# A change to a kernel

A Trainium2 kernel in raw Bass. Each change is traced through the code before it is run; then its result is given, and at the end why.

## The inputs

From the reference program:

~~~python
kernel_name = 'mk_flamingo_gated_d4_seqx_r8_870fe3'
~~~

The reference program's inputs, by name, type and shape:

~~~text
x: float32 [64, 128, 128]
ctx_1024: float32 [64, 120, 128]
mask_1x1xSxS2_ik1: int32 [1, 1, 128, 120]
g_xattn: float32 [4]
g_ffn: float32 [4]
L0_xattn_Wq: float32 [8, 8]
L0_xattn_Wk: float32 [8, 8]
L0_xattn_Wv: float32 [8, 8]
L0_xattn_Wo: float32 [128, 128]
L0_xattn_bo: float32 [128]
L0_ffn_rW1: float32 [64, 128]
L0_ffn_rb1: float32 [64]
L0_ffn_ln_g: float32 [64]
L0_ffn_ln_b: float32 [64]
L0_ffn_rW2: float32 [8, 64]
L0_ffn_rb2: float32 [8]
L0_ffn_qW: float32 [8, 128, 128]
L0_ffn_qb: float32 [8, 128]
L0_ffn_kW: float32 [8, 128, 128]
L0_ffn_kb: float32 [8, 128]
L0_ffn_vW: float32 [8, 128, 128]
L0_ffn_vb: float32 [8, 128]
L0_ffn_oW: float32 [8, 128, 128]
L0_ffn_ob: float32 [8, 128]
L1_xattn_W_out: float32 [128, 128]
L1_ffn_gate_w: float32 [128, 32]
L1_ffn_gate_b: float32 [32]
L1_ffn_w1: float32 [32, 128, 512]
L1_ffn_b1: float32 [32, 512]
L1_ffn_w2: float32 [32, 512, 128]
L1_ffn_b2: float32 [32, 128]
L2_xattn_Wq: float32 [128, 128]
L2_xattn_Wk: float32 [128, 128]
L2_xattn_Wv: float32 [128, 128]
L2_xattn_Wo: float32 [128, 128]
L2_ffn_gate_w: float32 [128, 8]
L2_ffn_w1: float32 [8, 128, 512]
L2_ffn_w2: float32 [8, 512, 128]
L3_xattn_w_sim: float32 [384]
L3_xattn_b_sim: float32 [1]
L3_xattn_W_qv: float32 [512, 128]
L3_xattn_b_qv: float32 [128]
L3_ffn_Win: float32 [128, 64]
L3_ffn_bin_: float32 [64]
L3_ffn_W1: float32 [64, 16]
L3_ffn_b1: float32 [64, 16]
L3_ffn_W2: float32 [64, 16]
L3_ffn_b2: float32 [64]
L3_ffn_Wout: float32 [64, 128]
L3_ffn_bout: float32 [128]
~~~

## The kernel

This version passes the check below. Parts that the changes do not touch are left out, as marked.

~~~python
from contextlib import ExitStack
import concourse.bass as bass
from concourse import mybir
F32 = mybir.dt.float32
F16 = mybir.dt.float16
BF16 = mybir.dt.bfloat16
U32 = mybir.dt.uint32
ALU = mybir.AluOpType
ACT = mybir.ActivationFunctionType
AX = mybir.AxisListType
P = 128
B = 64
S = 128
D = 128
NC = 120
T = B * S
HEADS = 16
HD = D // HEADS
E0 = 8
E1, F1, CAP = 32, 512, 615
ROWS1 = -(-CAP // P) * P
E2, F2 = 8, 512
M3, I3 = 64, 16
EPS = 1e-5
# ... lines 25 to 31 stand in the diff
STAGES = ('x0', 'f0', 'x1', 'f1', 'x2', 'f2', 'x3', 'f3')
class Core:
    def __init__(self, nc, ctx):
        self.nc, self.ctx, self.names, self.numbers = nc, ctx, {}, set()
        sb = self.sb
        self.x = sb("x", [P, B, D])
        self.xnT = sb("xnT", [P, B * S])
        self.ctxT = sb("ctxT", [P, B * NC])
        self.ident = sb("ident", [P, P])
        self.ident_bf = sb("ident_bf", [P, P], BF16)
# ... lines 42 to 44 left out
    def sb(self, name, shape, dt=F32, ctx=None):
        return (ctx or self.ctx).enter_context(self.nc.sbuf_tensor(self.unique(name), shape, dt))
# ... lines 47 to 58 left out
def load_inputs(nc, core, inp):
# ... lines 60 to 62 left out
    with ExitStack() as ctx:
        cbuf = [core.sb(f"cbuf{i}", [NC, GB, D], ctx=ctx) for i in range(2)]
        gates = core.sb("gates", [P, 8], ctx=ctx)
        pc = [core.ps(f"pc{i}", [P, GB * NC], ctx) for i in range(2)]
        s_x, s_g, s_zero, s_ident = (core.sem(n, ctx) for n in ("li_x", "li_g", "li_zero", "li_ident"))
        s_ctx = [core.sem(f"li_ctx{i}", ctx) for i in range(2)]
        s_tr, s_out = (core.sem(n, ctx) for n in ("li_tr", "li_out"))
        with nc.Block() as block:
# ... lines 71 to 85 left out
            def _(pool):
# ... lines 87 to 91 left out
                pool.tensor_copy(core.ident_bf[:, :], ident[:, :]).then_inc(s_ident, 1)
# ... lines 93 to 106 left out
            def _(act):
# ... lines 108 to 110 left out
                with act.Fori(0, steps // 2) as it:
                    for par in range(2):
                        g = it * 2 + par
                        act.wait_ge(s_tr, g + 3)
                        act.activation(core.ctxT[:, bass.ds(g * (GB * NC), GB * NC)], pc[par][:, :],
                                       ACT.Copy).then_inc(s_out, 1)
                act.wait_ge(s_out, steps + 2)
def layernorm_transpose(nc, core, name):
# ... lines 119 to 122 left out
    N, PER = B // PARTS, steps // PARTS
    with ExitStack() as ctx:
# ... lines 125 to 130 left out
        s_st, s_ar, s_std, s_rstd, s_xn_dve, s_xn_act, s_tr, s_out = (
            core.sem(f"{name}_{n}", ctx) for n in ("st", "ar", "std", "rstd", "xn_dve", "xn_act", "tr", "out"))
        with nc.Block() as block:
            @block.vector
            def _(dve):
                def moments(part):
                    cols = bass.ds(part * N, N)
                    for j in range(N):
                        dve.bn_stats(stats[:, part * N + j, :], x[:, part * N + j, :]).then_inc(s_st, 1)
                    dve.wait_ge(s_st, part * N + N)
# ... lines 141 to 144 left out
                    dve.tensor_tensor(t[2], stats[:, cols, 2], stats[:, cols, 5], ALU.add).then_inc(s_ar, 1)
                    dve.wait_ge(s_ar, part * 7 + 3)
                    dve.tensor_scalar(core.mean[:, cols], t[0], 0.5, None, ALU.mult).then_inc(s_ar, 1)
                    dve.scalar_tensor_tensor(t[1], t[1], 0.25, t[1], ALU.mult, ALU.mult).then_inc(s_ar, 1)
                    dve.tensor_scalar(t[2], t[2], 1.0 / D, EPS, ALU.mult, ALU.add).then_inc(s_ar, 1)
                    dve.wait_ge(s_ar, part * 7 + 6)
                    dve.tensor_tensor(t[0], t[1], t[2], ALU.add).then_inc(s_ar, 1)
                def invert(part):
                    cols = bass.ds(part * N, N)
                    dve.wait_ge(s_std, part + 1)
                    dve.reciprocal(core.rstd[:, cols], std[:, cols]).then_inc(s_rstd, 1)
                    dve.wait_ge(s_rstd, part * 5 + 1)
                    r, t = core.rstd[:, cols], tmp[1][:, cols]
                    dve.scalar_tensor_tensor(t, r, -0.5, r, ALU.mult, ALU.mult).then_inc(s_rstd, 1)
                    dve.wait_ge(s_rstd, part * 5 + 2)
                    dve.tensor_tensor(t, t, tmp[0][:, cols], ALU.mult).then_inc(s_rstd, 1)
                    dve.wait_ge(s_rstd, part * 5 + 3)
                    dve.scalar_tensor_tensor(r, t, 1.5, r, ALU.add, ALU.mult).then_inc(s_rstd, 1)
                    dve.wait_ge(s_rstd, part * 5 + 4)
                    dve.scalar_tensor_tensor(shift[:, cols], core.mean[:, cols], -1.0, r, ALU.mult,
                                             ALU.mult).then_inc(s_rstd, 1)
                    dve.wait_ge(s_rstd, part * 5 + 5)
# ... lines 167 to 196 left out
            def _(act):
                def root(part):
                    act.wait_ge(s_ar, part * 7 + 7)
                    cols = bass.ds(part * N, N)
                    act.activation(std[:, cols], tmp[0][:, cols], ACT.Sqrt).then_inc(s_std, 1)
                def take(g, par):
                    act.wait_ge(s_tr, g + 3)
                    act.activation(core.xnT[:, bass.ds(g * (GB * S), GB * S)], pT[par][:, :],
                                   ACT.Copy).then_inc(s_out, 1)
                def apply(part):
                    act.wait_ge(s_rstd, part * 5 + 5)
                    for k in range(PER):
                        g = part * PER + k
# ... lines 210 to 220 left out
                with act.Fori(1, PARTS - 1) as part:
                    root(part + 1)
                    apply(part)
# ... lines 224 to 226 left out
def store_output(nc, core, out):
    with ExitStack() as ctx:
        s_st = core.sem("so_store", ctx)
        with nc.Block() as block:
            @block.sync
            def _(sp):
                ov = out.rearrange("b s d -> s b d")
                for g in range(4):
                    sp.dma_start(ov[:, 16 * g:16 * g + 16, :], core.x[:, 16 * g:16 * g + 16, :]).then_inc(s_st, 16)
                sp.wait_ge(s_st, 64)
def head_attention(nc, core, name, wq, wk, wv, wo, scale, bias=None, mask=None, ctx_keys=True, experts=1,
                   gate=None, coef=None, sigmoid=False):
# ... lines 239 to 245 stand in the diff
    with ExitStack() as ctx:
        def sb(n, shape, dt=F32):
            return core.sb(f"{name}_{n}", shape, dt, ctx)
        def sem(n):
# ... lines 250 to 252 left out
        xs = [sb(f"xs{i}", [D, 2 * S]) for i in range(2)]
        kvs = [sb(f"kvs{i}", [D, 2 * NC]) for i in range(2)] if ctx_keys else xs
        q_half = sb("q_half", [P, 2, 2 * S], F16)
        k_half = sb("k_half", [P, 2, 2 * NK], F16)
# ... lines 257 to 266 stand in the diff
            sums = sb("sums", [P, S])
            recip = sb("recip", [P, S])
            is_sum = sb("is_sum", [P, 2])
            sum_last = sb("sum_last", [P, 32])
            o_norm = sb("o_norm", [P, 2 * S])
            spread = sb("spread", [P, 2, P])
        if mask is not None:
            maskraw = sb("maskraw", [P, NC], mybir.dt.int32)
            maskneg = sb("maskneg", [P, NC], BF16)
            ones_row = sb("ones_row", [1, NC], BF16)
            maxrow = [sb(f"maxrow{i}", [1, HEADS, S], BF16) for i in range(2)]
        if bias is not None:
            b_q, b_k, b_v = sb("b_q", [P, 1]), sb("b_k", [P, 1]), sb("b_v", [P, 2])
        k_dram = nc.dram_tensor(f"{name}_k_dram", (2, TERMS, P, 2 * NK), F16, kind="Internal").ap()
        q_dram = nc.dram_tensor(f"{name}_q_dram", (2, TERMS, P, 2 * S), F16, kind="Internal").ap()
        ps_misc = core.ps(f"{name}_ps_misc", [P, 512], ctx)
        ps_o = core.ps(f"{name}_ps_o", [P, 512], ctx)
        ps_sum = core.ps(f"{name}_ps_sum", [P, 512], ctx)
        ps_s = [core.ps(f"{name}_ps_s{i}", [P, 512], ctx) for i in range(2)]
        ps_st = [core.ps(f"{name}_ps_st{i}", [P, 512], ctx) for i in range(3)]
        ps_qk = ps_s[0]
        ps_v, ps_mt, ps_out = ps_misc[:, 0:256], ps_misc[0:HEADS, 256:384], ps_misc[:, 384:512]
        s_init, s_w, s_xs, s_qk, s_qhi, s_khi, s_qlo, s_klo = (
            sem(n) for n in ("init", "w", "xs", "qk", "qhi", "khi", "qlo", "klo"))
        s_stack = [sem(f"stack{i}") for i in range(2)]
        s_pv, s_v, s_score, s_max, s_mt, s_neg, s_negd, s_st, s_prob = (
            sem(n) for n in ("pv", "v", "score", "max", "mt", "neg", "negd", "st", "prob"))
        s_bounce, s_sumc = sem("bounce"), sem("sumc")
        s_av, s_o, s_sum, s_rec, s_norm, s_out, s_upd = (
# ... lines 296 to 302 stand in the diff
        s_fold, s_wo, s_wo_in, s_turn = sem("fold"), sem("wo"), sem("wo_in"), sem("turn")
        s_mask, s_pad, s_qke = sem("mask"), sem("pad"), sem("qke")
        s_set = sem("set")
        INIT = 1 + 32 * softmax + 16 * (mask is not None)
        FREE = (s_sumc, s_bounce, s_qlo, s_klo, s_pv, s_v, s_max, s_mt, s_neg, s_negd, s_st, s_prob, s_av, s_o, s_rec, s_norm,
                s_out, s_upd)
# ... lines 309 to 330 left out
        with nc.Block() as block:
            @block.sync
            def _(sp):
                for s in FREE:
                    sp.sem_inc(s, AHEAD[id(s)])
                if softmax:
                    sp.dma_start(spread[:, :, :], core.inp["spread"]).then_inc(s_init, 16)
                    sp.dma_start(is_sum[:, :], core.inp["is_sum"]).then_inc(s_init, 16)
                if mask is not None:
                    sp.dma_start(maskraw[:, :], mask).then_inc(s_init, 16)
                def stack_pair(pr, par):
                    sp.wait_ge(s_qlo, cnt(s_qlo, pr + 1))
                    sp.wait_ge(s_klo, cnt(s_klo, pr + 1))
                    sp.dma_start(k_dram[par, 0:2].rearrange("a p n -> p a n"), k_half[:, :, :]).then_inc(s_bounce, 16)
                    sp.dma_start(k_dram[par, 2], k_half[:, 0, :]).then_inc(s_bounce, 16)
                    sp.dma_start(q_dram[par, 1:3].rearrange("a p n -> p a n"), q_half[:, :, :]).then_inc(s_bounce, 16)
# ... lines 347 to 358 stand in the diff
                            sp.wait_ge(s, cnt(s, e * n))
                            sp.sem_inc(s_turn, 1)
                    for w, d in ((w_q, wq), (w_k, wk), (w_v, wv)):
                        sp.dma_start(w[:, :], d[bass.ds(e, 1), :, :].rearrange("a i o -> (a i) o")).then_inc(s_w, 16)
# ... lines 363 to 366 left out
                    sp.wait_ge(s_upd, cnt(s_upd, e * U))
# ... lines 368 to 373 left out
                def slot(u, pr, kp, k, j, scores, soft, values, output, next_pair, e):
                    par, i = j // 2, j % 2
                    if i == 0 and next_pair:
                        stack_pair(pr + 1, 1 - par)
                steps(sp, slot, first)
            @block.gpsimd
            def _(pool):
                clears = [(zeros[:, :], 0.0)]
# ... lines 382 to 388 stand in the diff
                    clears.append((ones_row[:, :], 1.0))
                for n, (dst, value) in enumerate(clears):
                    pool.memset(dst, value).then_inc(s_set, 1)
                    pool.wait_ge(s_set, n + 1)
                pool.sem_inc(s_init, 1)
                def copy_pair(pr, kp, par):
                    pool.wait_ge(s_pv, cnt(s_pv, pr - 1))
                    todo = [(xs, core.xnT, 2 * S)] + ([(kvs, core.ctxT, 2 * NC)] if ctx_keys else [])
                    for dst, src, n in todo:
                        if isinstance(kp, int):
                            pool.tensor_tensor(dst[par][:, :], src[:, kp * n:(kp + 1) * n], zeros[:, 0:n],
                                               ALU.add).then_inc(s_xs, 1)
                        else:
                            pool.tensor_copy(dst[par][:, :], src[:, bass.ds(kp * n, n)]).then_inc(s_xs, 1)
# ... lines 403 to 409 left out
                def make_half(pr, n, src, half, made, low):
                    if n == 0:
                        pool.wait_ge(s_qke, pr * 2 + 2)
                        pool.wait_ge(s_bounce, cnt(s_bounce, pr * 64))
                    pool.tensor_tensor(half[:, 0, :], src[:, :], zeros[:, 0:src.shape[1]], ALU.add).then_inc(made, 1)
                    pool.wait_ge(made, pr + 1)
                    pool.tensor_tensor(half[:, 1, :], src[:, :], half[:, 0, :], ALU.subtract).then_inc(low, 1)
                def slot(u, pr, kp, k, j, scores, soft, values, output, next_pair, e):
                    if j % 2 == 0 and next_pair == 2:
                        copy_pair(pr + 2, kp + 2, j // 2)
                    if j % 2 == 1 and next_pair == 2:
# ... lines 421 to 425 left out
            def _(pe):
                def project_qk(pr, par, u=None):
                    pe.wait_ge(s_xs, (pr + 1) * n_xs)
                    if u is not None and softmax:
                        pe.wait_ge(s_max, cnt(s_max, u * 4 + 3))
                    pe.wait_ge(s_qlo, cnt(s_qlo, pr))
                    pe.wait_ge(s_klo, cnt(s_klo, pr))
                    pe.matmul(ps_qk[:, 0:2 * S], w_q[:, :], xs[par][:, :], start=True, stop=True)
                    pe.matmul(ps_qk[:, 256:256 + 2 * NK], w_k[:, :], kvs[par][:, :], start=True,
                              stop=True).then_inc(s_qk, 1)
                def transpose_maxima(u, pr, i, j):
                    pe.wait_ge(s_v, cnt(s_v, pr * 2 + 2 * i))
                    pe.wait_ge(s_upd, cnt(s_upd, u - 3))
                    pe.wait_ge(s_max, cnt(s_max, u * 4))
                    pe.transpose(ps_mt, rowmax[(j - 1) % 2][:, :], ident[:, :]).then_inc(s_mt, 1)
                def project_v(u, pr, par, soft, output):
                    pe.wait_ge(s_upd, cnt(s_upd, u - 3))
                    if soft and softmax:
                        pe.wait_ge(s_neg, cnt(s_neg, u))
                    for i in range(2):
# ... lines 446 to 496 stand in the diff
                    for half in range(2):
# ... lines 498 to 505 stand in the diff
                        mm = pe.matmul(ps_out, src[:, half * S:(half + 1) * S], w_o[:, half, :], start=half == 0,
                                       stop=half == 1)
                    mm.then_inc(s_out, 1)
                pe.wait_ge(s_init, INIT)
                if softmax:
                    pe.wait_ge(s_pad, 10)
                if mask is not None:
                    pe.wait_ge(s_mask, 1)
                def first(e):
                    pe.wait_ge(s_w, (e + 1) * (16 * wdma))
                    project_qk(e * PAIRS, 0, None if isinstance(e, int) else e * U - 1)
                    project_qk(e * PAIRS + 1, 1)
                def fold_bias(e):
                    for half in range(2):
                        mm = pe.matmul(ps_out[0:1, :], b_v[:, half:half + 1], w_o[:, half, :], start=half == 0,
                                       stop=half == 1)
                    mm.then_inc(s_fold, 1)
                def slot(u, pr, kp, k, j, scores, soft, values, output, next_pair, e):
# ... lines 524 to 526 left out
                    if i == 0 and scores:
                        pe.wait_ge(s_stack[par], (pr - par) * (8 * DMAS) + 16 * DMAS)
                    if soft and softmax:
                        transpose_maxima(u, pr, i if scores else 0, j)
                    if scores and softmax:
# ... lines 532 to 564 stand in the diff
                act.wait_ge(s_init, INIT)
                def take_qk(pr):
                    act.wait_ge(s_qk, pr + 1)
                    act.wait_ge(s_qlo, cnt(s_qlo, pr))
                    act.wait_ge(s_klo, cnt(s_klo, pr))
                    for dst, src, b in ((q_full, ps_qk[:, 0:2 * S], 0), (k_full, ps_qk[:, 256:256 + 2 * NK], 1)):
                        if bias is not None:
                            ins = act.activation(dst[:, :], src, ACT.Identity, bias=(b_q, b_k)[b][:, 0:1])
                        else:
                            ins = act.activation(dst[:, :], src, ACT.Copy)
                        ins.then_inc(s_qke, 1)
                def take_v(pr, par):
                    act.wait_ge(s_pv, cnt(s_pv, pr + 1))
                    act.wait_ge(s_av, cnt(s_av, pr * 2 - 2))
                    for i in range(2):
# ... lines 580 to 599 stand in the diff
                                   scale=is_sum[:, 0:1]).then_inc(s_sumc, 1)
                def first(e):
                    take_qk(e * PAIRS)
                    take_qk(e * PAIRS + 1)
# ... lines 604 to 610 stand in the diff
                def slot(u, pr, kp, k, j, scores, soft, values, output, next_pair, e):
                    i = j % 2
                    if soft and softmax:
# ... lines 614 to 626 stand in the diff
                if softmax:
                    dve.memset(sum_last[:, :], 0.0).then_inc(s_pad, 1)
                    dve.wait_ge(s_pad, 1)
                    dve.memset(sum_last[:, 27:28], 1.0).then_inc(s_pad, 1)
                dve.wait_ge(s_init, INIT)
                for i in range(2):
                    for jj in range(2):
                        if softmax:
                            dve.memset(strided(vpad[i][jj][:, :, :, :], 24, [[512, P], [129, 3], [32, 4]]), 1.0).then_inc(s_pad, 1)
# ... lines 636 to 647 stand in the diff
                    dve.wait_ge(s_negd, cnt(s_negd, u * 16))
                    dve.tensor_scalar(negmax[:, :], ps_mt, -1.0, None, ALU.mult).then_inc(s_neg, 1)
                def invert(u):
# ... lines 651 to 661 stand in the diff
                    by = gate[:, bass.ds(k * experts + e, 1)] if gate is not None else coef
                    dve.scalar_tensor_tensor(xb, ps_out, by, xb, ALU.mult, ALU.add).then_inc(s_upd, 1)
                def first(e):
                    pass
                def slot(u, pr, kp, k, j, scores, soft, values, output, next_pair, e):
# ... lines 667 to 678 stand in the diff
                    if bias is not None and isinstance(k, int) and k == 1:
                        dve.wait_ge(s_fold, e + 1)
                        dve.tensor_tensor(w_o[0:1, 1, :], w_o[0:1, 1, :], ps_out[0:1, :], ALU.add).then_inc(s_wo, 1)
                steps(dve, slot, first)
                dve.wait_ge(s_upd, cnt(s_upd, experts * U))
# ... lines 684 to 693 left out
    def __init__(self, core, name, ctx, ahead=0):
# ... lines 695 to 701 left out
def project_tokens(nc, core, name, srcT, w, M, dst, bias=None):
    GB = 4
    steps = B // GB
    with ExitStack() as ctx:
        w_sb = core.sb("w_sb", [P, P], ctx=ctx)
        b_sb = core.sb("b_sb", [P, 1], ctx=ctx)
        rows = [core.sb(f"rows{i}", [P, GB * S], ctx=ctx) for i in range(2)]
# ... lines 709 to 711 left out
        s_mm, s_rows, s_tr, s_out = (Signal(core, f"{name}_{n}", ctx, a) for n, a in
                                     (("mm", 0), ("rows", 2), ("tr", 2), ("out", 2)))
# ... lines 714 to 757 left out
def transpose_tokens(nc, core, name, src, dstT):
    GB = 4
    steps = B // GB
    with ExitStack() as ctx:
        tile = [core.sb(f"tile{i}", [P, GB, P], ctx=ctx) for i in range(2)]
        ps_t = [core.ps(f"ps_t{i}", [P, GB * S], ctx) for i in range(2)]
        s_in, s_tr, s_out = (Signal(core, f"{name}_{n}", ctx, a) for n, a in (("in", 0), ("tr", 2), ("out", 2)))
        with nc.Block() as block:
# ... lines 766 to 769 left out
            def _(dve):
                def slot(i, j, live):
                    dve.wait_ge(s_tr.sem, s_tr.after(i - 1))
                    dve.tensor_copy(tile[j][:, :, :], src[:, bass.ds(i * GB, GB), :]).then_inc(s_in.sem, 1)
# ... lines 774 to 784 left out
            def _(act):
                def slot(i, j, live):
                    act.wait_ge(s_tr.sem, s_tr.after(i + 1))
                    act.activation(dstT[:, bass.ds(i * (GB * S), GB * S)], ps_t[j][:, :], ACT.Copy).then_inc(s_out.sem, 1)
                skewed(act, steps, 0, 2, slot)
                act.wait_ge(s_out.sem, s_out.after(steps))
def top_two(nc, core, name, logits, E, oh, w, rank=None):
    with ExitStack() as ctx:
# ... lines 793 to 801 left out
        with nc.Block() as block:
# ... lines 803 to 809 left out
            def _(dve):
                done = [0]
                def step(ins):
                    done[0] += 1
                    ins.then_inc(s_step, 1)
                    dve.wait_ge(s_step, done[0])
# ... lines 816 to 832 left out
            def _(act):
                act.wait_ge(s_step, 12)
                act.activation(ex[:, :], top[1][:, :], ACT.Exp).then_inc(s_exp, 1)
def layer0_gates(nc, core, inp, gate):
    H = D // 2
    with ExitStack() as ctx:
        h = core.sb("h", [P, B, P], ctx=ctx)
        project_tokens(nc, core, "r0a", core.xnT, inp["r0_w1"], P, h, inp["r0_b1"])
        with ExitStack() as ictx:
# ... lines 842 to 846 left out
            s_c, s_st, s_step, s_pow = (core.sem(f"r0n_{n}", ictx) for n in ("c", "st", "step", "pow"))
            with nc.Block() as block:
# ... lines 849 to 860 left out
                def _(dve):
                    done = [0]
                    def step(ins):
                        done[0] += 1
                        ins.then_inc(s_step, 1)
                        dve.wait_ge(s_step, done[0])
                    with dve.Fori(0, B // 4) as it:
                        for j in range(4):
                            dve.bn_stats(stats[:, it * 4 + j, :], h[:, it * 4 + j, 0:H]).then_inc(s_st, 1)
# ... lines 870 to 913 left out
def context_attention(nc, core, name, w_out, scale, coef, mix=None):
    GB = 4
    steps = B // GB
    with ExitStack() as ctx:
        query = [core.sb(f"{name}_query{i}", [P, GB * S], ctx=ctx) for i in range(2)]
        values = [core.sb(f"{name}_values{i}", [NC, GB, D], ctx=ctx) for i in range(4)]
        probs = [core.sb(f"{name}_probs{i}", [P, GB, P], ctx=ctx) for i in range(2)]
# ... lines 921 to 935 left out
        ps_s, ps_t, ps_a, ps_o = ([core.ps(f"{name}_{n}{i}", [P, 512], ctx) for i in range(2)]
# ... lines 937 to 939 left out
        s_query, s_score, s_max, s_exp, s_rec, s_pn, s_tr, s_pt, s_av, s_at, s_out, s_upd = (
# ... lines 941 to 944 left out
        with nc.Block() as block:
# ... lines 946 to 977 left out
            def _(act):
                act.wait_ge(s_w, wdma)
                act.wait_ge(s_zero, 2)
                def slot(i, j, live):
                    p = j % 2
                    if live(0):
                        act.wait_ge(s_score.sem, s_score.after(i - 1))
                        src = core.xnT[:, bass.ds(i * (GB * S), GB * S)]
# ... lines 986 to 1011 left out
            def _(pe):
                pe.wait_ge(s_w, wdma)
                def slot(i, j, live):
# ... lines 1015 to 1022 left out
                    if live(3):
# ... lines 1024 to 1029 left out
                        for b in range(GB):
                            out = ps_o[1 - p][:, b * D:(b + 1) * D]
                            cols = slice(b * S, (b + 1) * S)
# ... lines 1033 to 1047 left out
                    if live(1):
                        ready = s_exp if mix is None else s_pn
# ... lines 1050 to 1114 left out
def best_token_context(nc, core, name, w_sim, w1, b_sim, hc):
    GB = 4
    steps = B // GB
    with ExitStack() as ctx:
        own = core.sb("own", [P, B, 1], ctx=ctx)
        best = core.sb("best", [P, P], ctx=ctx)
        wide = nc.dram_tensor(f"{name}_wide", (B, S), F32, kind="Internal").ap()
        project_tokens(nc, core, f"{name}p", core.xnT, w1, 1, own, b_sim)
        with ExitStack() as ictx:
            w = core.sb("w", [P, 2], ctx=ictx)
            query = [core.sb(f"query{i}", [P, GB * S], ctx=ictx) for i in range(2)]
            ps_s = [core.ps(f"ps_s{i}", [P, 512], ictx) for i in range(2)]
# ... lines 1127 to 1131 left out
            s_query, s_score, s_best = (Signal(core, f"{name}_{n}", ictx, 2) for n in ("query", "score", "best"))
# ... lines 1133 to 1187 left out
        with ExitStack() as ictx:
            rows = [core.sb(f"rows{i}", [P, GB * S], ctx=ictx) for i in range(2)]
# ... lines 1190 to 1192 left out
            with nc.Block() as block:
                @block.sync
                def _(sp):
                    start_ahead(sp, (s_prod, s_hc))
                    def slot(i, j, live):
                        sp.wait_ge(s_prod.sem, s_prod.after(i - 1))
                        src = wide[bass.ds(i * GB, GB), :].rearrange("b s -> (b s)").partition_broadcast(P)
# ... lines 1200 to 1226 left out
def dense_experts(nc, core, name, w1_dram, w2_dram, gate):
    GB, CH = 4, F2 // P
    steps = B // GB
    with ExitStack() as ctx:
# ... lines 1231 to 1236 left out
        s_h, s_rel, s_y, s_upd = (Signal(core, f"{name}_{n}", ctx, a) for n, a in
# ... lines 1238 to 1299 left out
def feature_mlps(nc, core, name, inp, coef):
    GB, CH = 4, M3 * I3 // P
    steps = B // GB
    with ExitStack() as ctx:
# ... lines 1304 to 1310 left out
        ps_s = [core.ps(f"ps_s{i}", [P, GB * S], ctx) for i in range(4)]
        ps_g = [core.ps(f"ps_g{i}", [P, GB * S], ctx) for i in range(2)]
        ps_o = [core.ps(f"ps_o{i}", [P, GB * D], ctx) for i in range(2)]
        s_w, s_shift = (core.sem(f"{name}_{n}", ctx) for n in ("w", "shift"))
        s_s, s_hid, s_used, s_g, s_gsb, s_out, s_upd = (Signal(core, f"{name}_{n}", ctx, a) for n, a in (
# ... lines 1316 to 1383 left out
def dispatch_tables(nc, core, inp, place, fetch, weight):
    with ExitStack() as ctx:
# ... lines 1386 to 1395 left out
        before = core.sb("before", [P, P], ctx=ctx)
        ones = core.sb("ones", [P, P], ctx=ctx)
        pos, full, row, base = (core.sb(n, [P, B], ctx=ctx) for n in ("pos", "full", "row", "base"))
        N, BANKS = B * E1, B * E1 // 512
# ... lines 1400 to 1402 left out
        with nc.Block() as block:
# ... lines 1404 to 1411 left out
            def _(pe):
                pe.wait_ge(s_c, 17)
                pe.wait_ge(s_step, 1)
                for i in range(BANKS):
                    cols = slice(i * 512, (i + 1) * 512)
# ... lines 1417 to 1419 left out
            def _(dve):
                done = [0]
# ... lines 1422 to 1429 left out
                for i in range(BANKS):
                    cols = slice(i * 512, (i + 1) * 512)
                    step(dve.tensor_copy(ahead[:, cols], ps_b[i][:, :]))
                    step(dve.tensor_copy(counts[0][:, cols], ps_n[i][:, :]))
                src, shift = 0, E1
                while shift < N:
# ... lines 1436 to 1438 left out
                    src, shift = 1 - src, shift * 2
# ... lines 1440 to 1456 left out
FILL = 8
def clear_rows(nc, core, xe, zero, s_fill):
    with nc.Block() as block:
# ... lines 1460 to 1463 left out
        def _(sp):
            sp.wait_ge(s_fill[0], 1)
            rows = xe.rearrange("(f p r) d -> f p (r d)", f=FILL, p=P)
# ... lines 1467 to 1510 left out
def expert_mlps(nc, core, name, inp, xe, ye):
    CH, FC, HALF = ROWS1 // P, F1 // P, ROWS1 // 2
    with ExitStack() as ctx:
        rows = [core.sb(f"rows{i}", [P, CH, D], ctx=ctx) for i in range(2)]
# ... lines 1515 to 1526 left out
        s_st = [core.sem(f"{name}_st{i}", ctx) for i in range(2)]
        s_tr, s_xT, s_h, s_gelu, s_y, s_out = (Signal(core, f"{name}_{n}", ctx, a) for n, a in (
            ("tr", 2), ("xT", 2), ("h", 8), ("gelu", 8), ("y", 4), ("out", 3)))
# ... lines 1530 to 1633 left out
        s_upd = Signal(core, "ga_upd", ctx, 3)
# ... lines 1635 to 1675 left out
def routed_experts(nc, core, inp):
    xe = nc.dram_tensor("f1_xe", (E1 * ROWS1, D), F32, kind="Internal").ap()
# ... lines 1678 to 1692 left out
        core = Core(nc, ctx)
        core.inp = inp
# ... lines 1695 to 1847 left out
~~~

## The check

Each version is built for the chip and then run in the instruction-level simulator with its race detector on. The run must end, and the outputs must be finite and agree with the reference within bounds. A version can fail by a data race, a semaphore race, a deadlock, NaN or inf, wrong values, a read of memory that it has not written, or a refusal by the build. The simulator fills memory that was never written with NaN and refuses most reads of bytes that still belong to an earlier tile. The race detector takes semaphore waits and drains, with what follows from them, as order. Queue order serves between TensorE's matmuls and transposes, except in the row-tile case below; on another engine it does not order a compute instruction's write after an earlier compute instruction's read, whatever the distance. It also counts as data races, when nothing orders them, two engines on one PSUM bank and 32-partition quadrant, reads included; two matmuls from different row tiles of one tiling mode into one bank and quadrant; and two Pool instructions in which different Q7 cores both read or both write the same 16 partitions, the cores being counted from each operand's start partition. A wait on an engine's compute instruction covers its earlier compute instructions. Most reads of SBUF or PSUM bytes last written under another tensor's name are refused, padding included.

## Change 1, to the kernel above

~~~diff
--- before.py
+++ after.py
@@ -25,7 +25,8 @@
 MASKED = -1e20
 SETS = 4
 TERMS = 3
-KROWS = TERMS * SETS * HD
+TILE = 64
+KROWS = TERMS * 2 * HD
 MAXROW = KROWS
 def strided(ap, offset, dims):
     return bass.AP(tensor=ap.tensor, offset=offset, ap=dims)
@@ -239,7 +240,7 @@
     NK = NC if ctx_keys else S
     PAIRS = B // 2
     U = B
-    DMAS = 1 + 4
+    DMAS = 2 + 4
     softmax = not sigmoid
     krows = KROWS + 1 if softmax and mask is None else KROWS
     x, ident = core.x, core.ident
@@ -257,10 +258,10 @@
         zeros = sb("zeros", [P, 2 * S])
         q_full, k_full = sb("q_full", [P, 2 * S]), sb("k_full", [P, 2 * NK])
         kst = [sb(f"kst{i}", [P, SETS, 2, NK], F16) for i in range(2)]
-        qbd = [sb(f"qbd{i}", [P, SETS, 4, 2, S], F16) for i in range(2)]
+        qbd = [sb(f"qbd{i}", [P, SETS, 2, 2, S], F16) for i in range(2)]
         vpad = [[sb(f"vpad{i}{j}", [P, SETS, 4, 32]) for j in range(2)] for i in range(2)]
         probs = [sb(f"probs{i}", [P, SETS, 4 * S]) for i in range(2)]
-        o_sb = sb("o_sb", [P, 2 * S])
+        o_sb = [sb(f"o_sb{i}", [P, 2 * S]) for i in range(2)]
         if softmax:
             rowmax = [sb(f"rowmax{i}", [P, HEADS]) for i in range(2)]
             negmax = sb("negmax", [HEADS, S], BF16 if mask is not None else F16)
@@ -296,7 +297,7 @@
             sem(n) for n in ("av", "o", "sum", "rec", "norm", "out", "upd"))
         AHEAD = {id(s_qlo): 1, id(s_klo): 1, id(s_pv): 2, id(s_v): 3, id(s_max): 2, id(s_mt): 2,
                  id(s_neg): 2, id(s_negd): 1, id(s_st): 9, id(s_prob): 9, id(s_av): 3, id(s_o): 1, id(s_rec): 1,
-                 id(s_norm): 1, id(s_out): 1, id(s_upd): 4, id(s_sumc): 1, id(s_bounce): 1, id(s_qk): 0}
+                 id(s_norm): 2, id(s_out): 2, id(s_upd): 4, id(s_sumc): 1, id(s_bounce): 1, id(s_qk): 0}
         def cnt(s, n):
             return n + AHEAD.get(id(s), 0)
         wdma, wo_dma = (3, 1) if bias is None else (5, 2)
@@ -347,12 +348,15 @@
                     sp.dma_start(q_dram[par, 0], q_half[:, 0, :]).then_inc(s_bounce, 16)
                     sp.wait_ge(s_bounce, cnt(s_bounce, (pr + 1) * 64))
                     sp.wait_ge(s_st, cnt(s_st, pr * 8 - 8))
-                    sp.dma_start(kst[par][0:KROWS, :, :, :].rearrange("p t i k -> p (t i k)"),
-                                 k_dram[par].rearrange("a (r t) n -> (a r) (t n)", t=SETS)).then_inc(s_stack[par], 16)
+                    for h in range(2):
+                        src = k_dram[par].rearrange("a (r h t) n -> h (a r) (t n)", h=2, t=SETS)[h]
+                        sp.dma_start(kst[par][TILE * h:TILE * h + KROWS, :, :, :].rearrange("p t i k -> p (t i k)"),
+                                     src).then_inc(s_stack[par], 16)
                     for s in range(4):
+                        half, row = s // 2, TILE * (s % 2)
                         src = q_dram[par].rearrange("a (d s t) n -> s (a d) t n", s=4, t=SETS)[s]
-                        sp.dma_start(qbd[par][s:KROWS:4, :, s, :, :].rearrange("p t i q -> p t (i q)"), src
-                                     ).then_inc(s_stack[par], 16)
+                        sp.dma_start(qbd[par][row + half:row + KROWS:2, :, half, :, :].rearrange("p t i q -> p t (i q)"),
+                                     src).then_inc(s_stack[par], 16)
                 def first(e):
                     if not isinstance(e, int):
                         for s, n in ((s_qk, PAIRS), (s_qke, 2 * PAIRS), (s_pv, PAIRS)):
@@ -382,7 +386,7 @@
                 for i in range(2):
                     clears.append((qbd[i][:, :, :, :, :], 0.0))
                     if softmax and mask is None:
-                        clears.append((kst[i][MAXROW:MAXROW + 1, :, :, :], 1.0))
+                        clears.append((kst[i][:, :, :, :], 1.0))
                     for j in range(2):
                         clears.append((vpad[i][j][:, :, :, :], 0.0))
                 if mask is not None:
@@ -446,51 +450,66 @@
                         mm = pe.matmul(ps_v[0:NK, i * D:(i + 1) * D], kvs[par][:, i * NK:(i + 1) * NK], w_v[:, :],
                                        start=True, stop=True)
                     mm.then_inc(s_pv, 1)
-                def score(u, c, j):
-                    par, i, bank = j // 2, j % 2, ps_s[c % 2]
-                    pe.wait_ge(s_max, cnt(s_max, u * 4 + c - 1))
+                def score(u, p, j):
+                    par, i = j // 2, j % 2
+                    pe.wait_ge(s_max, cnt(s_max, u * 4 + 2 * p))
                     if mask is not None:
-                        pe.matmul(bank[:, 0:4 * NK], core.ident_bf[:, :],
-                                  strided(maskneg[:, :], 0, [[NC, P], [0, 4], [1, NC]]), start=True, stop=False,
-                                  skip_group_check=True)
-                    for s in range(4):
-                        mm = pe.matmul(bank[:, s * NK:(s + 1) * NK], qbd[par][0:KROWS, c, s, i, :],
-                                       kst[par][0:KROWS, c, i, :], start=mask is None, stop=True,
-                                       skip_group_check=mask is not None)
-                    mm.then_inc(s_score, 1)
-                def score_t(u, c, j):
-                    par, i, bank = j // 2, j % 2, ps_st[c % 3]
-                    if c == 0 and softmax:
+                        for h in range(2):
+                            pe.matmul(ps_s[h][:, 0:4 * NK], core.ident_bf[:, :],
+                                      strided(maskneg[:, :], 0, [[NC, P], [0, 4], [1, NC]]), start=True, stop=False,
+                                      skip_group_check=True)
+                    for c in range(2 * p, 2 * p + 2):
+                        for half in range(2):
+                            col = (2 * (c % 2) + half) * NK
+                            for h in range(2):
+                                rows = slice(TILE * h, TILE * h + KROWS)
+                                mm = pe.matmul(ps_s[h][:, col:col + NK], qbd[par][rows, c, half, i, :],
+                                               kst[par][rows, c, i, :], start=mask is None, stop=True,
+                                               skip_group_check=mask is not None)
+                                if c % 2 == 1 and half == 1:
+                                    mm.then_inc(s_score, 1)
+                def score_t(u, p, j):
+                    par, i = j // 2, j % 2
+                    banks = [ps_st[(2 * p + h) % 3][0:NK, :] for h in range(2)]
+                    if p == 0 and softmax:
                         pe.wait_ge(s_negd, cnt(s_negd, (u + 1) * 16))
-                    elif c == 0 and i == 0:
-                        pass
-                    pe.wait_ge(s_prob, cnt(s_prob, u * 4 + (1 if c == 3 else 0)))
-                    out = bank[0:NK, :]
-                    mm = pe.matmul(out, kst[par][0:krows, c, i, :], qbd[par][0:krows, c, :, i, :], start=True,
-                                   stop=mask is None, skip_group_check=mask is not None)
+                    pe.wait_ge(s_prob, cnt(s_prob, u * 4 + p))
                     if mask is not None:
-                        pe.matmul(out, maskneg[:, :], strided(core.ident_bf[:, :], 0, [[P, P], [0, 4], [1, P]]),
-                                  start=False, stop=False, skip_group_check=True)
-                        mm = pe.matmul(out, ones_row[:, :], maxrow[i][:, 4 * c:4 * c + 4, :], start=False, stop=True,
-                                       skip_group_check=True)
-                    mm.then_inc(s_st, 1)
-                def weigh(u, c, j):
+                        for h in range(2):
+                            pe.matmul(banks[h], maskneg[:, :],
+                                      strided(core.ident_bf[:, :], 0, [[P, P], [0, 4], [1, P]]),
+                                      start=True, stop=False, skip_group_check=True)
+                    for c in range(2 * p, 2 * p + 2):
+                        cols = slice((c % 2) * 2 * S, (c % 2 + 1) * 2 * S)
+                        for h in range(2):
+                            rows = slice(TILE * h, TILE * h + krows)
+                            mm = pe.matmul(banks[h][:, cols], kst[par][rows, c, i, :], qbd[par][rows, c, :, i, :],
+                                           start=mask is None, stop=mask is None, skip_group_check=mask is not None)
+                            if mask is None and c % 2 == 1:
+                                mm.then_inc(s_st, 1)
+                    if mask is not None:
+                        for h in range(2):
+                            pe.matmul(banks[h], ones_row[:, :], maxrow[i][:, 8 * h + 4 * p:8 * h + 4 * p + 4, :],
+                                      start=False, stop=True, skip_group_check=True).then_inc(s_st, 1)
+                def weigh(u, j):
                     par, i = j // 2, j % 2
-                    pe.wait_ge(s_prob, cnt(s_prob, u * 4 + c + 1))
-                    if c == 0:
-                        pe.wait_ge(s_o, cnt(s_o, u))
-                    half = 0 if c < 3 else 1
-                    for s in range(4):
-                        mm = pe.matmul(ps_o[32 * s:32 * s + 32, half * S:half * S + S], vpad[par][i][0:NK, c, s, :],
-                                       probs[i][0:NK, c, s * S:(s + 1) * S], start=c == 0, stop=c == 3,
-                                       skip_group_check=True)
-                    if c == 3 and softmax:
+                    pe.wait_ge(s_o, cnt(s_o, u))
+                    for c in range(SETS):
+                        if c % 2 == 0:
+                            pe.wait_ge(s_prob, cnt(s_prob, u * 4 + c + 2))
+                        cols = slice(0, S) if c < 3 else slice(S, 2 * S)
                         for s in range(4):
+                            part = (2 * (c % 2) + s // 2) * S
+                            mm = pe.matmul(ps_o[32 * s:32 * s + 32, cols], vpad[par][i][0:NK, c, s, :],
+                                           probs[i][0:NK, 2 * (c // 2) + s % 2, part:part + S], start=c == 0, stop=c == 3,
+                                           skip_group_check=True)
+                    if softmax:
+                        for s in range(4):
+                            part = (2 + s // 2) * S
                             mm = pe.matmul(ps_o[32 * s:32 * s + 32, 0:S], sum_last[0:NK, :],
-                                           probs[i][0:NK, c, s * S:(s + 1) * S], start=False, stop=True,
+                                           probs[i][0:NK, 2 + s % 2, part:part + S], start=False, stop=True,
                                            skip_group_check=True)
-                    if c == 3:
-                        mm.then_inc(s_av, 1)
+                    mm.then_inc(s_av, 1)
                 def spread_sums(u):
                     pe.wait_ge(s_norm, cnt(s_norm, u))
                     pe.wait_ge(s_rec, cnt(s_rec, u + 1))
@@ -498,8 +517,8 @@
                         mm = pe.matmul(ps_sum[:, half * S:(half + 1) * S], spread[:, half, :], recip[:, :],
                                        start=True, stop=True)
                     mm.then_inc(s_sum, 1)
-                def project_out(u):
-                    src, ready = (o_norm, s_norm) if softmax else (o_sb, s_o)
+                def project_out(u, j):
+                    src, ready = (o_norm, s_norm) if softmax else (o_sb[j % 2], s_o)
                     pe.wait_ge(ready, cnt(ready, u + 1))
                     pe.wait_ge(s_upd, cnt(s_upd, u))
                     for half in range(2):
@@ -532,33 +551,30 @@
                         if i == 0:
                             pe.wait_ge(s_qke, (pr + (2 if next_pair else 1)) * 2)
                         score(u, 0, j)
+                    if i == 0 and scores:
+                        project_v(u, pr, par, soft, output)
+                    if output and softmax:
+                        spread_sums(u - 3)
+                    if values:
+                        weigh(u - 2, (j - 2) % 4)
+                    if scores and softmax:
                         score(u, 1, j)
-                    for c in range(SETS):
-                        if c == 3 and soft:
-                            score_t(u - 1, 0, (j - 1) % 4)
-                        if values:
-                            weigh(u - 2, c, (j - 2) % 4)
-                        if c == 0 and output and softmax:
-                            spread_sums(u - 3)
-                        if scores and softmax and c < 2:
-                            score(u, c + 2, j)
-                        if c == 0 and i == 0 and scores:
-                            project_v(u, pr, par, soft, output)
-                        if c == 2 and i == 1 and next_pair == 2:
-                            project_qk(pr + 2, par, u)
-                        if c == 2 and output:
-                            pe.wait_ge(s_v, cnt(s_v, pr * 2 + (2 if scores else 0)))
-                            if soft and softmax:
-                                pe.wait_ge(s_neg, cnt(s_neg, u))
-                            project_out(u - 3)
+                    if soft:
+                        score_t(u - 1, 0, (j - 1) % 4)
+                    if i == 1 and next_pair == 2:
+                        project_qk(pr + 2, par, u)
+                    if output:
+                        pe.wait_ge(s_v, cnt(s_v, pr * 2 + (2 if scores else 0)))
+                        if soft and softmax:
+                            pe.wait_ge(s_neg, cnt(s_neg, u))
+                        project_out(u - 3, j - 3)
                     if isinstance(k, int) and k == 1:
                         pe.wait_ge(s_wo_in, (e + 1) * (16 * wo_dma))
                         if bias is not None:
                             pe.wait_ge(s_neg, cnt(s_neg, u))
                             fold_bias(e)
-                    for c in range(1, SETS):
-                        if soft:
-                            score_t(u - 1, c, (j - 1) % 4)
+                    if soft:
+                        score_t(u - 1, 1, (j - 1) % 4)
                 steps(pe, slot, first)
             @block.scalar
             def _(act):
@@ -580,20 +596,20 @@
                         src = ps_v[0:NK, i * D:(i + 1) * D].rearrange("p (t s d) -> p t s d", t=SETS, s=4)
                         dst = strided(vpad[par][i][:, :, :, :], 0, [[512, NK], [136, SETS], [32, 4], [1, HD]])
                         act.activation(dst, src, ACT.Copy).then_inc(s_v, 1)
-                def exponents(u, c, j):
+                def exponents(u, n, j):
                     i = j % 2
-                    act.wait_ge(s_st, cnt(s_st, u * 4 + c + 1))
-                    if c == 0:
+                    act.wait_ge(s_st, cnt(s_st, u * 4 + n + 1))
+                    if n == 0:
                         act.wait_ge(s_av, cnt(s_av, u - 1))
-                    act.activation(probs[i][0:NK, c, :], ps_st[c % 3][0:NK, :], ACT.Sigmoid if sigmoid else ACT.Exp,
+                    act.activation(probs[i][0:NK, n, :], ps_st[n % 3][0:NK, :], ACT.Sigmoid if sigmoid else ACT.Exp,
                                    scale=scale).then_inc(s_prob, 1)
-                def take_o(u):
+                def take_o(u, j):
                     act.wait_ge(s_av, cnt(s_av, u + 1))
                     done = s_norm if softmax else s_out
-                    act.wait_ge(done, cnt(done, u))
+                    act.wait_ge(done, cnt(done, u - 1))
                     if softmax:
                         take_sums(u)
-                    act.activation(o_sb[:, :], ps_o[:, 0:2 * S], ACT.Copy).then_inc(s_o, 1)
+                    act.activation(o_sb[j % 2][:, :], ps_o[:, 0:2 * S], ACT.Copy).then_inc(s_o, 1)
                 def take_sums(u):
                     act.wait_ge(s_rec, cnt(s_rec, u))
                     act.activation(sums[:, :], ps_o[:, 0:S], ACT.Identity, bias=is_sum[:, 1:2],
@@ -604,7 +620,7 @@
                 def place_maxima(u, j):
                     act.wait_ge(s_neg, cnt(s_neg, u + 1))
                     if mask is None:
-                        dst = qbd[j // 2][MAXROW:MAXROW + 1, :, :, j % 2, :].rearrange("p t s q -> p (t s) q")
+                        dst = qbd[j // 2][MAXROW:TILE + MAXROW + 1:TILE, :, :, j % 2, :].rearrange("p t s q -> p (t s) q")
                     else:
                         dst = maxrow[j % 2][:, :, :]
                     act.dma_start(dst, negmax[:, :]).then_inc(s_negd, 16)
@@ -614,13 +630,16 @@
                         place_maxima(u - 1, (j - 1) % 4)
                     if i == 0 and scores:
                         take_v(pr, j // 2)
+                    if values:
+                        take_o(u - 2, j - 2)
+                    if soft:
+                        exponents(u - 1, 0, j - 1)
+                        exponents(u - 1, 1, j - 1)
                     if i == 1 and next_pair == 2:
                         take_qk(pr + 2)
-                    for c in range(SETS):
-                        if soft:
-                            exponents(u - 1, c, j - 1)
-                        if c == 0 and values:
-                            take_o(u - 2)
+                    if soft:
+                        exponents(u - 1, 2, j - 1)
+                        exponents(u - 1, 3, j - 1)
                 steps(act, slot, first)
             @block.vector
             def _(dve):
@@ -636,12 +655,13 @@
                             dve.memset(strided(vpad[i][jj][:, :, :, :], 384, [[512, P], [32, 4]]), 1.0).then_inc(s_pad, 1)
                 if mask is not None:
                     dve.tensor_scalar(maskneg[:, :], maskraw[:, :], 0.0, MASKED, ALU.is_equal, ALU.mult).then_inc(s_mask, 1)
-                def maxima(u, c, j):
-                    dve.wait_ge(s_score, u * 4 + c + 1)
-                    if c == 0:
+                def maxima(u, n, j):
+                    dve.wait_ge(s_score, u * 4 + n + 1)
+                    if n == 0:
                         dve.wait_ge(s_mt, cnt(s_mt, u - 1))
-                    dve.tensor_reduce(rowmax[j % 2][:, 4 * c:4 * c + 4],
-                                      ps_s[c % 2][:, 0:4 * NK].rearrange("p (s k) -> p s k", s=4), AX.X,
+                    first_head = 8 * (n % 2) + 4 * (n // 2)
+                    dve.tensor_reduce(rowmax[j % 2][:, first_head:first_head + 4],
+                                      ps_s[n % 2][:, 0:4 * NK].rearrange("p (s k) -> p s k", s=4), AX.X,
                                       ALU.max).then_inc(s_max, 1)
                 def negate(u):
                     dve.wait_ge(s_mt, cnt(s_mt, u + 1))
@@ -651,11 +671,11 @@
                     dve.wait_ge(s_sumc, cnt(s_sumc, u + 1))
                     dve.wait_ge(s_sum, u)
                     dve.reciprocal(recip[:, :], sums[:, :]).then_inc(s_rec, 1)
-                def normalise(u):
+                def normalise(u, j):
                     dve.wait_ge(s_sum, u + 1)
                     dve.wait_ge(s_o, cnt(s_o, u + 1))
                     dve.wait_ge(s_out, cnt(s_out, u))
-                    dve.tensor_tensor(o_norm[:, :], o_sb[:, :], ps_sum[:, 0:2 * S], ALU.mult).then_inc(s_norm, 1)
+                    dve.tensor_tensor(o_norm[:, :], o_sb[j % 2][:, :], ps_sum[:, 0:2 * S], ALU.mult).then_inc(s_norm, 1)
                 def update(u, k, e):
                     dve.wait_ge(s_out, cnt(s_out, u + 1))
                     xb = x[:, k, :]
@@ -667,12 +687,12 @@
                     par, i = j // 2, j % 2
                     if soft and softmax:
                         negate(u - 1)
-                    for c in range(SETS):
+                    for n in range(4):
                         if scores and softmax:
-                            maxima(u, c, j)
-                        if c == 1 and output and softmax:
-                            normalise(u - 3)
-                        if c == 3 and output:
+                            maxima(u, n, j)
+                        if n == 1 and output and softmax:
+                            normalise(u - 3, j - 3)
+                        if n == 3 and output:
                             update(u - 3, k - 3, e)
                     if values and softmax:
                         invert(u - 2)
~~~

### Trace

1. Hunks in order.
- Constants: `TILE = 64`, `KROWS` 96 → 48, so `MAXROW` is 48.
- `DMAS` 5 → 6 (target of `s_stack`).
- `qbd` loses half its head axis; `o_sb` becomes two buffers.
- `AHEAD` of `s_norm` and `s_out` 1 → 2.
- `stack_pair`: two kst DMAs, four re-addressed qbd DMAs.
- Pool clears all of `kst` to 1.0.
- PE: `score`, `score_t`, `weigh` rewritten for row tiles at 0 and 64; banks `ps_s`, `ps_st`, `ps_o`; slot reordered.
- ACT: `exponents`, `take_o`, `place_maxima`, slot order.
- DVE: `maxima` head order, `normalise` buffer.

2. Do K and Q rows still meet? `"a (r h t) n -> h (a r) (t n)"` with h=2, t=4 gives r=16, and channel = 8r+4h+t; 3*16 = 48 rows at 0 or 64. Q uses channel = 16d+4s+t. With s = 2*half+h this gives r = 2d+half. The destination `row + half:row + KROWS:2` holds 24 rows, row a*16+2d+half, the same index as K. Both source merges are uniform (16*8 = 128, 8*16 = 128). The other half's rows in each column block stay zero from the Pool clear. Data agree.

3. `kst` clear against its DMA: rows 48 and 112 must remain 1.0, and the DMAs write 0–47 and 64–111. The first stack waits for `s_qlo`, incremented by a Pool instruction after every clear (`pool.wait_ge(s_set, n + 1)`), so the clear is ordered. `krows` = 49 reads 0–48 and 64–112: all written under `kst` and `qbd`. With a mask, or with sigmoid, only 48 rows are read.

4. `s_stack`: six DMAs of 16 = 96 per pair. The wait `(pr - par) * (8 * DMAS) + 16 * DMAS` is 96 for pairs 0 and 1, 192 for pair 2. Before overwriting, SP waits `cnt(s_st, pr * 8 - 8)`. `score_t` still increments `s_st` twice per p, four per unit, so for pr=2 the count 8 means units 0–3 except pair 1: exactly pair 0 finished.

5. `score` banks: h selects `ps_s[h]`, so simultaneous row tiles use different banks. p=0 waits for 4u maxima, p=1 for 4u+2; maxima n reads bank n%2. For u=0, p=1 waits for two maxima, both banks read. `s_score` rises twice per p, matching `u * 4 + n + 1`. Could h=1's increment arrive before h=0's and satisfy n=0's wait? The Trainium skill's TensorE page states that matmuls complete in program order even across tiles, and the h=0 matmul is issued first.

6. `ps_qk` is `ps_s[0]`: `project_qk` waits `u * 4 + 3`, i.e. maxima n=2, the last reader of that bank. The next `score` into it has i=0 and waits for `s_qke`. `take_qk` therefore precedes the overwrite.

7. `score_t` banks: p=0 uses 0, 1; p=1 uses 2, 0. Thus bank 0 is written from row tile 0 and then row tile 64, where queue order would not suffice. The second pair waits `cnt(s_prob, u * 4 + 1)`: `exponents(u,0)` ran, and it waited for the `s_st` of the h=0, c=1 matmul. On the next unit p=0 waits for 4u, which includes `exponents(u-1,3)` on bank 0. Both crossings go through a semaphore chain. Bank 1 is always h=1, bank 2 always h=0.

8. Mask form: full-height `maskneg` matmul with `start=True` over all 512 columns, then row-tile matmuls accumulating, then the one-row `ones_row`. Is that a row-tile collision in the bank of h=1? The heights are 128, 64 and a one-row operand, hence distinct tiling modes, whereas the check names different row tiles of one mode. `has_written` bits are set over all columns by the first matmul, so later ones add. Addition order changes only how scores disappear beside -1e20.
 In `score`, 4*120 = 480 columns are seeded likewise; without a mask each piece is a single start matmul.

9. Head order. Bank h at phase p, block 2*(c%2)+half, is head 8h+4p+2(c%2)+half = 8h+2c+half. `first_head = 8 * (n % 2) + 4 * (n // 2)` matches. `maxrow[i][:, 8 * h + 4 * p:...]` matches. The unmasked DMA writes partitions 48 and 112 with (t s) = 2c+half, again the same order; the stride is uniform at 2*S. Shapes are [2,8,128] against [16,128], both 2048 elements. Partitions are on dim 0 on each side as written. The former [1,16,128] against [16,128] shows that identical ranks are not demanded; whether the builder accepts this split is not settled by a printed line, a small residual.

10. `weigh`: probabilities of (c, s) sit in n = 2*(c//2)+s%2, block 2*(c%2)+s//2, which is what is read. `sum_last` uses n = 2+s%2, block 2+s//2: c=3. Waits at c=0 and c=2 ask for 2 and 4 `s_prob` counts. Column starts at c=0 clear each quadrant's bits, so c=3's other columns overwrite, and `sum_last` accumulates onto columns 0:S as intended.

11. `o_sb` double buffer: `take_o(u)` waits `cnt(done, u - 1)`, i.e. consumer u-2 finished, the last user of that buffer. For u=0 this is 1 against an initial 2. `project_out` and `normalise` use (j-3)%2, the parity of u-3. `sums` is still protected by `s_rec`, and `ps_o` by `s_o` before `weigh`.

12. Cycle search, slot u. PE: transpose, `score` 0, `project_v`, spread, weigh, `score` 1, `score_t` 0, `project_qk`, `project_out`, `score_t` 1. ACT: maxima DMA, `take_v`, `take_o(u-2)`, exponents 0–1, `take_qk`, exponents 2–3. DVE: negate, maxima 0–1, normalise, maxima 2–3, update, invert.
 `weigh(u-2)` needs exponents from ACT slot u-1 and `take_o(u-3)`, also slot u-1. `project_qk` needs maxima 2, behind `normalise(u-3)`, whose `spread_sums` is earlier on PE. `score_t` 1 needs exponent 0, behind `take_o(u-2)`, whose weigh is earlier on PE. `take_qk` needs `project_qk` and the `s_qlo` and `s_klo` counts that `project_qk` itself waits for. At u=1, `soft` begins with no take_o; in the drain no scores are awaited. No cycle appears in the printed lines.

13. Misc bank: `project_v` waits for update u-4 and `s_neg`; `project_out` waits for `s_v`, `s_neg` and the preceding update. The move leaves those waits attached to their writes.

14. Operands: start partitions 0 and 64 are legal; 256 output columns stay in one bank. SBUF shrinks by 8 KiB in `qbd` and grows by 1 KiB in `o_sb`.

15. No fault found. The riskiest access is bank 0 of `ps_st` shared by both row tiles, closed by `pe.wait_ge(s_prob, cnt(s_prob, u * 4 + p))`. The remaining doubts are the differently split maxima DMA and detector treatment of mixed tile heights. The forecast is a pass.

Verdict before the run: it passes the check (chance of passing: 77 in 100).

### Result

The version failed with a data race.

~~~text
PsumBankConflict: PSUM bank conflict (core 0): PE WRITE(f0_ps_misc) and the earlier DVE READ(f0_ps_misc) both use PSUM bank 0, partitions 0-31, and nothing orders them: the earlier instruction is DVE instruction #1476 and engine PE is only synchronized with DVE instructions through #1475.
Prior Instruction I-8945 : DVE TensorScalarPtr out=[dt.float32@x_set+8064:[[8192, 128], [1, 128]]] in=[dt.float32@f0_ps_misc_set+384:[[512, 128], [1, 128]], dt.float32@gate0_set:R[DVE_tmp_8950][[512, 128], [1, 1]], dt.float32@x_set+8064:[[8192, 128], [1, 128]]] op0=AluOpType.mult reverse0=False op1=AluOpType.add reverse1=False apply_transpose=False is_tensor_scalar_addr=False is_scalar_tensor_tensor=True is_tensor_tensor_scan=False negate_second_output=False  update:S[f0_upd]++1
Current Instruction I-5304 :  PE Matmult wait:S[f0_upd]>=R[PE_tmp_5301] out=[dt.float32@f0_ps_misc_set:[[512, 128], [1, 128]]] in=[dt.float32@f0_w_v_set:[[128, 128], [1, 128]], dt.float32@f0_xs0_set:[[256, 128], [1, 128]]] start_tensor_calc=True stop_tensor_calc=True tile_size=(128, 128) tile_position=(0, 0) 
~~~

## Trying a fix

The message sets PE's write of f0_ps_misc columns 0-127, reading f0_xs0, against DVE's read of columns 384-511. That read is the update of `x[:, 63, :]` (x offset 8064 = 63*128), DVE #1476; PE knows DVE through #1475. This is project_v in an expert's first slot, u = e*U, after the previous expert's drain. Its wait, `cnt(s_upd, u - 3)`, covers updates only through e*U-4. Formerly `score(u, 2, j)` came first and waited for maxima(u, 0), queued on DVE behind that update. The diff moved project_v ahead of every such wait; `score(u, 0, j)` asks only for the previous unit's maxima. A repair can count all u earlier updates there. Waiting inside project_v also serves sigmoid, which has no maxima. transpose_maxima, with the same u-3, waits for a maximum of its own expert.

~~~diff
--- before.py
+++ after.py
@@ -444,5 +444,5 @@
                     pe.transpose(ps_mt, rowmax[(j - 1) % 2][:, :], ident[:, :]).then_inc(s_mt, 1)
                 def project_v(u, pr, par, soft, output):
-                    pe.wait_ge(s_upd, cnt(s_upd, u - 3))
+                    pe.wait_ge(s_upd, cnt(s_upd, u - 3 if soft else u))
                     if soft and softmax:
                         pe.wait_ge(s_neg, cnt(s_neg, u))
~~~

In the first slot `soft` is likely false, so PE waits for update(e*U-1), whose project_out stands earlier in the PE queue; no cycle arises, and for expert 0 the initial 4 satisfies it. From the second slot on, u-3 covers the latest update. No buffer or increment changes. The left-out `steps` could set the flags otherwise, and the masked row-tile matmuls may still hide a second fault, but the printed waits look sufficient. Chance of passing: 82 in 100.

The patched version passed the check.

The run confirms that the count closes the race; it does not test the sigmoid form alone, and the patched version was not run on a chip. The patch cures the fault and gives up only overlap between the last update and the restart. By the printed waits, moving `project_v` behind `score(u, 1, j)` would also order the softmax form; that was not run. The forecast's "From the second slot on, u-3 covers the latest update" is false: in the third slot it misses update e*U-1, which the first slot's wait covers. That `soft` is false there rests on the left-out `steps`, but the pass bears it out: with `soft` true the patch would leave the failing wait unchanged.

## Why change 1 failed

The check forbids two engines unordered access to one PSUM bank and quadrant, even at disjoint columns. Before the change, DVE queue order behind an `s_max` wait protected these lines. The Trainium skill's PSUM page calls overlapping access to one bank and quadrant by two engines a real `PSUM_COLLISION`. Whether the accesses would overlap on a chip was not tried; fresh K/Q DMAs delay the PE.

The trace in hindsight. Step 13 went wrong. "The move leaves those waits attached to their writes" is so, but it took those waits to be enough. It credited `project_v` with an `s_neg` wait that is conditional on `soft`, and it took update u-4 as the latest possible reader, true only when units flow without a drain. It never listed the wait that used to run just before `project_v`.

Step 12 tried u = 1 and the drain, but not the first slot of the next expert. The evidence was printed: the multi-expert counts `e * U` and `e * PAIRS`, `if soft and softmax:`, and the diff's removed `score(u, c + 2, j)` standing ahead of `project_v` at `c == 0`. Putting u = 64 into `cnt(s_upd, u - 3)` leaves updates 61 to 63 uncovered by that wait. Step 15 consequently named bank 0 of `ps_st` as the riskiest access instead of `ps_misc`.

To carry over. When a PE write is moved ahead of another instruction's wait, list the engine order that wait supplied and redo the count at a pipeline restart after a drain, where a fixed lag such as `u - 3` is too weak and `soft` waits are absent.
